# A change to a kernel

A Trainium2 kernel in raw Bass. Each change is traced through the code before it is run; then its result is given, and at the end why.

## The inputs

From the reference program:

~~~python
kernel_name = 'mk_seq_postln_d2_jaxref_r8_5dfd17'
~~~

The reference program's inputs, by name, type and shape:

~~~text
L0_attn_x: float32 [2, 1024, 128]
L0_attn_basis_q: float32 [32, 128]
L0_attn_phase_q: float32 [128, 32]
L0_attn_amp_q: float32 [128, 32]
L0_attn_basis_k: float32 [32, 128]
L0_attn_phase_k: float32 [128, 32]
L0_attn_amp_k: float32 [128, 32]
L0_attn_basis_v: float32 [32, 128]
L0_attn_phase_v: float32 [128, 32]
L0_attn_amp_v: float32 [128, 32]
L0_attn_basis_o: float32 [32, 128]
L0_attn_phase_o: float32 [128, 32]
L0_attn_amp_o: float32 [128, 32]
L0_ffn_router_w: float32 [128, 8]
L0_ffn_w1: float32 [8, 128, 512]
L0_ffn_b1: float32 [8, 512]
L0_ffn_w2: float32 [8, 512, 128]
L0_ffn_b2: float32 [8, 128]
L0_ffn_sw1: float32 [128, 512]
L0_ffn_sb1: float32 [512]
L0_ffn_sw2: float32 [512, 128]
L0_ffn_sb2: float32 [128]
L1_attn_W_in: float32 [128, 512]
L1_attn_conv_w: float32 [256, 1, 4]
L1_attn_conv_b: float32 [256]
L1_attn_W_x: float32 [256, 40]
L1_attn_W_dt: float32 [8, 256]
L1_attn_b_dt: float32 [256]
L1_attn_A_log: float32 [256, 16]
L1_attn_D: float32 [256]
L1_attn_W_out: float32 [256, 128]
L1_ffn_cn_w1: float32 [128, 128]
L1_ffn_cn_b1: float32 [128]
L1_ffn_cn_w2: float32 [128, 64]
L1_ffn_cn_b2: float32 [64]
L1_ffn_cn_w3: float32 [64, 32]
L1_ffn_cn_b3: float32 [32]
L1_ffn_cn_w4: float32 [32, 1]
L1_ffn_cn_b4: float32 [1]
L1_ffn_gc_w1: float32 [128, 64]
L1_ffn_gc_b1: float32 [64]
L1_ffn_gc_w2: float32 [64, 32]
L1_ffn_gc_b2: float32 [32]
L1_ffn_gc_w3: float32 [32, 1]
L1_ffn_gc_b3: float32 [1]
L1_ffn_adaptive_range: float32 [1]
~~~

## The kernel

This version passes the check below. Parts that the changes do not touch are left out, as marked.

~~~python
from contextlib import ExitStack
import concourse.bass as bass
from concourse import mybir
F32 = mybir.dt.float32
BF16 = mybir.dt.bfloat16
I32 = mybir.dt.int32
ALU = mybir.AluOpType
ACT = mybir.ActivationFunctionType
AX = mybir.AxisListType.X
P = 128
B, L, C = 2, 1024, 128
NTOK = B * L
NT = NTOK // P
CH = 512
NCH = NTOK // CH
HEADS, HD, HARM = 16, 8, 32
UNITS = B * HEADS
ROWS = 9 * HD
TOP = 8 * HD
UNIT_LOADED, TWIN_LOADED = 6 * 16, 4 * 16
ALL_UNITS = UNITS // 4 * UNIT_LOADED
KT = L // P
SCALE = HD ** -0.5
EPS = 1e-5
TWO_PI = 6.283185307179586
PI_HI = 6.28125
PI_MID = 0.0019350051879882812
PI_LO = TWO_PI - PI_HI - PI_MID
ROUND = 12582912.0
EXP, FF, CAP = 8, 512, 640
FT, ST = FF // P, CAP // P
SLOTS = EXP * CAP
SHARED_SCALE = 0.1
EXP_FLOOR = -87.3
GATE_EPS = 1.1920929e-07
DIN, ST_N, TAPS, RANK = 256, 16, 4, 8
DT = DIN // P
# ... lines 38 to 43 stand in the diff
ARENA = 33 * 1024
B1_ROW, SB1_ROW, CONVB_ROW, BDT_ROW, D_ROW, CNB1_ROW, BROWS = 0, 32, 36, 38, 40, 42, 43
NPROB = 4
ITEMS, T_AT = 17, 4
MAXT_READ = 16 + T_AT + 1
LAST_READ = 16 + ITEMS + ITEMS * (UNITS - 2) + 1
class Chain:
    def __init__(self, eng, sem):
        self.eng, self.sem, self.n = eng, sem, 0
    def __call__(self, ins):
        self.mark(ins)
        self.wait()
    def mark(self, ins):
        ins.then_inc(self.sem, 1)
        self.n += 1
        return ins
    def wait(self):
        self.eng.wait_ge(self.sem, self.n)
def build(nc, a, out):
    ctx = ExitStack()
    with ctx:
        def sb(name, shape, dt=F32):
            return ctx.enter_context(nc.sbuf_tensor(name, shape, dt))
        def sem(name):
            return ctx.enter_context(nc.semaphore(name))
        def dram(name, shape, dt=F32):
            return nc.dram_tensor(name, shape, dt, kind="Internal").ap()
        pair = [ctx.enter_context(nc.psum_tensor(f"pair{i}", [P, 2 * CH], F32)) for i in range(4)]
        bank = [pair[i // 2][:, (i % 2) * CH:(i % 2 + 1) * CH] for i in range(8)]
        ring_bank, pv_bank, st_pair = bank[0:3], bank[3], pair[2:4]
        q_parts_d = dram("q_parts_d", [UNITS, 3, HD, L], BF16)
        k_parts_d = dram("k_parts_d", [UNITS, HD, 3, L], BF16)
# ... lines 76 to 82 stand in the diff
        ident = sb("ident", [P, P])
        ident_b = sb("ident_b", [P, P], BF16)
        xnum = sb("xnum", [P, NT, C + 1])
        xres = xnum[:, :, 0:C]
        xT = sb("xT", [P, NTOK])
        wph = sb("wph", [P, 4, HARM])
        wam = sb("wam", [P, 4, HARM])
        wtmp = sb("wtmp", [P, 3, P])
        basis = sb("basis", [P, C])
        wcosT = sb("wcosT", [P, P])
        weff = sb("weff", [P, 4, C])
        expand = sb("expand", [P, B * 4, P])
        AR = sb("arena", [P, ARENA])
        used = [0]
        def ar(nfloat):
            at = used[0]
            used[0] += nfloat
            assert used[0] <= ARENA, used[0]
            return AR[:, at:at + nfloat]
        q_split = ar(3 * NTOK // 2).bitcast(BF16).rearrange("p (a n) -> p a n", a=3)
        k_split = ar(3 * NTOK // 2).bitcast(BF16).rearrange("p (a n) -> p a n", a=3)
        resid = ar(NTOK).rearrange("p (c n) -> p c n", c=4)
        vtok = ar(NT * HEADS * HD).rearrange("p (b h k d) -> p b h k d", b=B, h=HEADS, k=KT)
        qbuf = ar(4 * L // 2).bitcast(BF16).rearrange("p (s n) -> p s n", s=4)
        kbuf = ar(4 * L // 2).bitcast(BF16).rearrange("p (s n) -> p s n", s=4)
        q2 = ar(4 * L // 2).bitcast(BF16).rearrange("p (s n) -> p s n", s=4)
        k2 = ar(4 * CH // 2).bitcast(BF16).rearrange("p (s n) -> p s n", s=4)
        probs = ar(NPROB * L).rearrange("p (s n) -> p s n", s=NPROB)
        vst = ar(2 * KT * 32).rearrange("p (s k m) -> p s k m", s=2, k=KT)
        pvs = ar(2 * CH).rearrange("p (s n) -> p s n", s=2)
        mx = ar(2 * 16).rearrange("p (s t h) -> p s t h", s=2, t=KT)
        rowmax = ar(2 * 8).rearrange("p (s n) -> p s n", s=2)
        neg1 = ar(8)
# ... lines 116 to 129 left out
        xeT = ar(2 * CAP).rearrange("p (s n) -> p s n", s=2)
        hT = ar(FT * CAP).rearrange("p (f n) -> p f n", f=FT)
        yer = ar(2 * ST * C).rearrange("p (s t c) -> p s t c", s=2, t=ST)
        hsT = ar(2 * FT * CH).rearrange("p (s f n) -> p s f n", s=2, f=FT)
        sw1 = sb("sw1", [P, FF])
        sw2 = sb("sw2", [P, FT, C])
        sb2 = sb("sb2", [P, C])
        b2all = sb("b2all", [P, EXP, C])
        rw = sb("rw", [P, EXP])
        before = sb("before", [P, P], BF16)
        ones_b = sb("ones_b", [P, P], BF16)
        rank = sb("rank", [P, EXP, NT])
        first = sb("first", [P, EXP, NT])
        carry = sb("carry", [P, EXP * NT])
        spill = sb("spill", [P, NT])
        R = {n: sb("r_" + n, [P, EXP, NT]) for n in ("lg", "ls", "ex", "gates", "t1", "t2")}
        RW = {n: sb("rw_" + n, [P, 2, EXP, NT]) for n in ("mask", "incl", "pos", "keep", "t")}
        mask_b = sb("mask_b", [P, 2, EXP, NT], BF16)
        rt = sb("rt", [P, 6, NT])
        rt2 = sb("rt2", [P, 6, 2, NT])
        cap1 = sb("cap1", [P, EXP])
        slot_i = sb("slot_i", [P, 2, NT], I32)
        slot_n = sb("slot_n", [P, EXP, ST])
        second = sb("second", [P, EXP, ST])
        vacant = sb("vacant", [P, EXP, ST])
        number = sb("number", [P, 2, ST])
        vrow = sb("vrow", [P, ST])
        back_i = sb("back_i", [P, 2, ST], I32)
        used[0] = 0
        uu = ar(B * DT * L).rearrange("p (g n) -> p g n", g=B * DT)
        delta = ar(B * DT * L).rearrange("p (g n) -> p g n", g=B * DT)
        du = ar(B * DT * L).rearrange("p (g n) -> p g n", g=B * DT)
        gate = ar(B * DT * L).rearrange("p (g n) -> p g n", g=B * DT)
# ... lines 163 to 168 stand in the diff
        Bs = ar(HRING * L).rearrange("p (s n) -> p s n", s=HRING)
        used[0] = ring0
        sp_w = ar(4 * L).rearrange("p (s n) -> p s n", s=4)
        bc_r = ar(NTOK)
        bc_p2 = ar(NTOK // 2).bitcast(BF16)
        used[0] = ring0 + 2 * HRING * L
        b_rows = ar(NTOK)
        dA_pair, c_pair, y_pair = (pair[0], pair[2]), pair[1], pair[3]
        used[0] = 0
        m1 = ar(NTOK).rearrange("p (c n) -> p c n", c=NCH)
        m2 = ar(2 * CH).rearrange("p (g n) -> p g n", g=2)
        m3 = ar(CH)
        tf = ar(NTOK).rearrange("p (c n) -> p c n", c=NCH)
        tw_in = ar(NTOK).rearrange("p (c n) -> p c n", c=NCH)
        tw_s = ar(NTOK).rearrange("p (c n) -> p c n", c=NCH)
        base = ar(NTOK).rearrange("p (c n) -> p c n", c=NCH)
        prod = ar(NTOK).rearrange("p (c n) -> p c n", c=NCH)
        U_PAIR, GATE_PAIR, DELTA_PAIR, BC_PAIR = (0, 1, 0, 3), (2, 3, 2, 2), (0, 3, 2, 0), (1, 1)
        win = sb("win", [P, 2 * DIN])
        convw = sb("convw", [P, DT, TAPS])
        wx = sb("wx", [P, DT, RANK + 2 * ST_N])
        wx3 = sb("wx3", [P, DT, 104])
        wdt = sb("wdt", [P, DIN])
        alog = sb("alog", [P, DT, ST_N])
        wout = sb("wout", [P, DT, C])
        sel = sb("sel", [96, 2 * ST_N, P], BF16)
        cw1, cw2, cw3, cw4 = (sb(f"cw{j + 1}", [P, n]) for j, n in enumerate((P, P // 2, P // 4, 1)))
        cb2, cb3, cb4 = sb("cb2", [P, 1]), sb("cb3", [P, 1]), sb("cb4", [P, 1])
        gw = [sb(f"gw{j}", sh) for j, sh in ((1, [P, 64]), (2, [64, 32]), (3, [32, 1]))]
        gb1, gb2, gb3 = sb("gb1", [64, 1]), sb("gb2", [32, 1]), sb("gb3", [P, 1])
        w4b, gw3b = sb("w4b", [P, P]), sb("gw3b", [32, P])
        rng = sb("rng", [P, 1])
        sgn = sb("sgn", [P, 1])
# ... lines 202 to 206 left out
        def one(tile, g):
            return tile[:, bass.ds(g, 1), :].rearrange("p o n -> p (o n)")
        S = {}
        def s_(name):
            if name not in S:
                S[name] = sem(name)
            return S[name]
# ... lines 214 to 229 left out
        def _(sp):
# ... lines 231 to 234 left out
            for row, n, src in ((B1_ROW, 32, a["L0_ffn_b1"].rearrange("e (f p) -> (e f) p", p=P)),
# ... lines 236 to 240 left out
                sp.dma_start(brow[row:row + n, :], src).then_inc(s_("brow_loaded"), 16)
            sp.dma_start(sw1[:, :], a["L0_ffn_sw1"]).then_inc(s_("ffn_loaded"), 16)
            sp.dma_start(sw2[:, :, :], a["L0_ffn_sw2"].rearrange("(f p) c -> p f c", p=P)).then_inc(s_("ffn_loaded"), 16)
            sp.dma_start(sb2[:, :], bass.AP(tensor=a["L0_ffn_sb2"].tensor, offset=0, ap=[[0, P], [1, C]]))\
                .then_inc(s_("ffn_loaded"), 16)
            sp.dma_start(b2all[:, :, :], bass.AP(tensor=a["L0_ffn_b2"].tensor, offset=0, ap=[[0, P], [C, EXP], [1, C]]))\
# ... lines 247 to 249 left out
            for dst, src in ((win[:, :], a[m + "W_in"]),
                             (convw[:, :, :], bass.AP(tensor=a[m + "conv_w"].tensor, offset=0, ap=[[TAPS, P], [P * TAPS, DT], [1, TAPS]])),
# ... lines 252 to 255 left out
                sp.dma_start(dst, src).then_inc(s_("mixer_loaded"), 16)
            def column(t):
                return t.rearrange("(p o) -> p o", o=1)
            def everywhere(t):
                return bass.AP(tensor=t.tensor, offset=0, ap=[[0, P], [1, 1]])
            for dst, src in [(cw1[:, :], a[f + "cn_w1"]), (cw2[:, :], a[f + "cn_w2"])] + \
# ... lines 262 to 269 left out
                sp.dma_start(dst, src).then_inc(s_("net_loaded"), 16)
            def store_parts(b):
                sp.wait_ge(s_("split_done"), 4 * b + 2)
                for part in range(3):
                    sp.dma_start(bass.AP(tensor=q_parts_d.tensor, offset=(b * HEADS * 3 + part) * HD * L,
# ... lines 275 to 277 left out
                sp.dma_start(bass.AP(tensor=k_parts_d.tensor, offset=b * HEADS * HD * 3 * L, ap=[[3 * L, P], [1, 3 * L]]),
# ... lines 279 to 282 left out
            def load_unit(u, slot):
                for dst, parts, at, ap in (
# ... lines 285 to 290 left out
                    sp.dma_start(dst, bass.AP(tensor=parts.tensor, offset=u * HD * 3 * L + at, ap=ap))\
# ... lines 292 to 295 left out
            def load_heads(u, n, loaded):
                row, b = (u % HEADS) * HD, u // HEADS
                for par in range(2):
                    src = bass.AP(tensor=head_out_d.tensor, offset=(u * 2 + par) * (HD + 1) * L,
                                  ap=[[2 * (HD + 1) * L, n], [L, HD], [1, L]])
                    sp.dma_start(o_par[row:row + n * HD, par, b * L:(b + 1) * L], src).then_inc(s_(loaded), 16)
            def load_dens(b, loaded):
                for par in range(2):
                    src = bass.AP(tensor=head_out_d.tensor, offset=((b * HEADS * 2 + par) * (HD + 1) + HD) * L,
                                  ap=[[L // 4, 4], [2 * (HD + 1) * L, HEADS], [1, L // 4]])
                    sp.dma_start(den[64 * b:64 * b + 64, par, :], src).then_inc(s_(loaded), 16)
            def store_head(u, s, pars=range(2)):
                sp.wait_ge(s_("pv_copied"), u + 2)
                for par in pars:
                    for qh in range(2):
                        g = 2 * par + qh
                        dst = bass.AP(tensor=head_out_d.tensor, offset=((u * 2 + par) * (HD + 1)) * L + qh * CH,
# ... lines 313 to 351 left out
            load_dens(1, "den_loaded1")
            load_heads(UNITS - 4, 4, "o_loaded1")
            def load_weights(e, s):
                sp.dma_start(w1r[:, s, :], bass.AP(tensor=a["L0_ffn_w1"].tensor, offset=e * C * FF, ap=[[FF, C], [1, FF]]))\
                    .then_inc(s_(f"expert_loaded{s}"), 16)
                sp.dma_start(w2r[:, s, :, :], bass.AP(tensor=a["L0_ffn_w2"].tensor, offset=e * FF * C,
                                                      ap=[[C, P], [P * C, FT], [1, C]])).then_inc(s_(f"expert_loaded{s}"), 16)
            def load_slots(e, s):
                sp.dma_start(xer[:, s, :, :], bass.AP(tensor=slot_x_d.tensor, offset=e * CAP * (C + 1),
                                                      ap=[[C + 1, P], [P * (C + 1), ST], [1, C + 1]]))\
                    .then_inc(s_(f"slots_loaded{s}"), 16)
            sp.wait_ge(s_("onorm_ready"), 4)
            for e in range(2):
                load_weights(e, e)
            sp.wait_ge(s_("scattered"), 2 * NT * 16)
            for e in range(2):
                load_slots(e, e)
            def expert_io(i, s):
                e = 2 * i + s
                sp.wait_ge(s_("xeT_done"), e + 1)
                sp.wait_ge(s_("number_kept"), e + 1)
                load_slots(e + 2, s)
                sp.wait_ge(s_("ye_ready"), e + 2)
                load_weights(e + 2, s)
            with sp.Fori(0, EXP // 2 - 1) as i:
                for s in range(2):
                    expert_io(i, s)
            for s in range(2):
                sp.wait_ge(s_(f"ye_stored{s}"), EXP // 2 * ST * 16)
            for gi in range(4):
                for w in range(2):
                    sp.dma_start(picked[:, w, 4 * gi:4 * gi + 4, :],
                                 picked_d[w * NTOK + gi * CH:w * NTOK + (gi + 1) * CH, :].rearrange("(t p) c -> p t c", p=P))\
# ... lines 385 to 398 stand in the diff
                    sp.dma_start(tw_in[dst:dst + 64, 2 * h:2 * h + 2, :].rearrange("p c n -> p (c n)"),
                                 xT[src:src + 64, h * L:(h + 1) * L]).then_inc(s_(f"loaded{h}"), 16)
            for i in range(CYCLES):
                for h in range(B):
                    twist(i, h)
            for gi in range(4):
                sp.wait_ge(s_("x4_ready"), 4 * gi + 4)
                sp.dma_start(out[gi // 2, (gi % 2) * CH:(gi % 2 + 1) * CH, :].rearrange("(t p) c -> p t c", p=P),
                             xres[:, 4 * gi:4 * gi + 4, :]).then_inc(s_("out_stored"), 16)
            sp.wait_ge(s_("out_stored"), 4 * 16)
        @block.gpsimd
        def _(pool):
            g = nc.gpsimd
            ch = Chain(pool, s_("pool_chain"))
            ch(g.memset(ident[:], 0.0))
            g.affine_select(out=ident[:], in_=ident[:], compare_op=ALU.not_equal, fill=1.0, base=0,
                            pattern=[[-1, P]], channel_multiplier=1).then_inc(s_("ident_ready"), 1)
            ch(g.iota(xnum[:, :, C:C + 1].rearrange("p t o -> p (t o)"), pattern=[[P, NT]], base=1, channel_multiplier=1,
                      allow_small_or_imprecise_dtypes=True))
            pool.wait_ge(s_("args_ready"), 1)
            for buf in (qbuf, kbuf):
                ch.mark(g.memset(buf[64:96, :, :].bitcast(F32), 0.0))
            ch.wait()
            g.memset(kbuf[96:99, :, :], 1.0).then_inc(s_("qk_cleared"), 1)
            pool.wait_ge(s_("qk_cleared"), 1)
            ch(g.memset(ident_b[:], 0.0))
            ch(g.affine_select(out=ident_b[:], in_=ident_b[:], compare_op=ALU.not_equal, fill=1.0, base=0,
                               pattern=[[-1, P]], channel_multiplier=1))
            ch.mark(g.memset(neg1[:, :], -1.0))
            ch(g.memset(vst[:, :, :, :], 0.0))
            ch(g.memset(vst[:, :, :, HD:HD + 1], 1.0))
            def stage_v(u, s):
                src = vtok[:, :, :, :, :].rearrange("p b h k d -> p (b h) k d")
                return g.tensor_copy(vst[:, s, :, 0:HD], src[:, bass.ds(u, 1), :, :].rearrange("p o k d -> p (o k) d"))
            def load_twin(u, slot):
                for dst, parts, at, ap in (
# ... lines 435 to 438 left out
                    pool.dma_start(dst, bass.AP(tensor=parts.tensor, offset=u * HD * 3 * L + at, ap=ap))\
# ... lines 440 to 486 left out
            def clear_sel(q):
                ch(g.affine_select(out=sel[:], in_=sel[:], compare_op=ALU.not_equal, fill=1.0, base=-32 * q,
                                   pattern=[[-1, 2 * ST_N], [0, P]], channel_multiplier=1))
# ... lines 490 to 528 left out
            for w in range(2):
                pool.wait_ge(s_("slot_ready"), w + 1)
                for t in range(NT):
                    g.indirect_dma_start(out=slot_x_d[:, :], out_offset=bass.IndirectOffsetOnAxis(ap=slot_i[:, w, t:t + 1], axis=0),
                                         in_=xnum[:, t, :], in_offset=None).then_inc(s_("scattered"), 16)
            def scatter_y(s, k):
                g.indirect_dma_start(out=picked_d[:, :],
                                     out_offset=bass.IndirectOffsetOnAxis(ap=back_i[:, s, k:k + 1], axis=0),
# ... lines 537 to 539 left out
                pool.wait_ge(s_("ye_ready"), 2 * i + s + 2)
                pool.sem_inc(s_("pool_waited"), 1)
                for k in range(ST):
                    scatter_y(s, k)
                pool.wait_ge(s_(f"ye_stored{s}"), ST * 16 * (i + 1))
                pool.sem_inc(s_("ye_left"), 1)
            with pool.Fori(0, EXP // 2 - 1) as i:
                for s in range(2):
                    scatter_expert(i, s)
            scatter_expert(EXP // 2 - 1, 0)
            pool.wait_ge(s_("back_ready"), EXP + 1)
            for k in range(ST):
                pool.wait_ge(s_("ye_ready"), EXP + 1 + k)
                scatter_y(1, k)
            for gi in range(1, 4):
                pool.wait_ge(s_("first_scaled"), gi)
                ag = acc[:, 4 * gi:4 * gi + 4, :]
                g.tensor_tensor(ag, ag, picked[:, 0, 4 * gi:4 * gi + 4, :], ALU.add).then_inc(s_("first_added"), 1)
            pool.wait_ge(s_("mixer_loaded"), 6 * 16)
            for k in range(3):
                ch.mark(g.tensor_copy(wx3[:, :, 32 * k:32 * k + 32], wx[:, :, RANK:RANK + 2 * ST_N]))
            g.tensor_copy(wx3[:, :, 96:104], wx[:, :, 0:RANK]).then_inc(s_("wx3_ready"), 1)
            ch.wait()
            pool.wait_ge(s_("wx3_ready"), 1)
            def small_term(q):
                pool.wait_ge(s_("sp_ln"), q + 1)
                pool.wait_ge(s_("sp_c"), q + 1)
                g.tensor_tensor(sp_l[:, q, :], sp_l[:, q, :], du[:, q, :], ALU.subtract).then_inc(s_("sp_small"), 1)
            small_term(0)
            pool.wait_ge(s_("bc_ready"), B)
            def finish_delta(q):
                pool.wait_ge(s_("sp_small"), q + 1)
                g.tensor_tensor(delta[:, q, :], delta[:, q, :], sp_l[:, q, :], ALU.add).then_inc(s_("later_terms"), 1)
# ... lines 573 to 578 stand in the diff
            for k in range(SCANS):
                q, n = k // ST_N, k % ST_N
                if q > 0 and n == 0:
                    pool.wait_ge(s_("later_terms"), 2 * q)
                pool.wait_ge(s_(f"b_spread{k % HRING}"), 16 * (k // HRING + 1))
                if k >= HRING:
# ... lines 585 to 590 stand in the diff
                    finish_delta(q + 1)
                if q + 1 < B * DT and n == 8:
                    finish_du(q + 1)
        @block.scalar
        def _(act):
            sc = nc.scalar
            ch = Chain(act, s_("act_chain"))
            for b in range(B):
                act.dma_start(xres[:, b * 8:b * 8 + 8, :],
                              a["L0_attn_x"][b].rearrange("(t p) c -> p t c", p=P)).then_inc(s_("x_loaded"), 16)
            for j, n in enumerate("qkvo"):
                act.dma_start(basis[32 * j:32 * j + 32, :], a[f"L0_attn_basis_{n}"]).then_inc(s_("basis_loaded"), 16)
            act.wait_ge(s_("args_ready"), 1)
            sc.activation(wtmp[:, 1, :], wtmp[:, 0, :], ACT.Sin).then_inc(s_("sin_done"), 1)
            for c in range(0, NCH, 2):
                act.wait_ge(s_("xT_done"), c + 1)
                sc.copy(xT[:, c * CH:(c + 1) * CH], bank[c][:, :]).then_inc(s_("xT_copied_a"), 1)
            n = 0
            for b in range(B):
                for w, split in ((0, q_split), (1, k_split)):
                    for c in (2 * b, 2 * b + 1):
                        act.wait_ge(s_("qk_done"), n + 1)
                        sc.copy(split[:, 0, c * CH:(c + 1) * CH], bank[4 * w + c][:, :]).then_inc(s_("part1_done"), 1)
                        act.wait_ge(s_("resid_done"), n + 1)
                        sc.copy(split[:, 1, c * CH:(c + 1) * CH], resid[:, n % 4, :]).then_inc(s_("part2_done"), 1)
                        n += 1
            for c in range(NCH):
                act.wait_ge(s_("v_done"), c + 1)
                b, t0 = c // 2, 4 * (c % 2)
                sc.copy(vtok[:, b, :, t0:t0 + 4, :].rearrange("p h k d -> p k h d"),
                        bank[c][:, :].rearrange("p (k h d) -> p k h d", k=4, h=HEADS)).then_inc(s_("v_copied"), 1)
            act.wait_ge(s_("constants_ready"), 1)
            for k in range(4):
# ... lines 624 to 628 left out
            def exps(G, kt, w):
                act.wait_ge(s_("st_done"), G + 2)
                act.wait_ge(s_("probs_free"), G + 1)
                sc.activation(probs[:, kt % NPROB, :], st_pair[kt % 2][:, :], ACT.Exp, scale=SCALE)\
# ... lines 633 to 636 left out
            def unit(i, s, last):
# ... lines 638 to 644 left out
                sc.copy(pvs[:, s % 2, :], pv_bank).then_inc(s_("pv_copied"), 1)
                if last and s == 3:
                    act.wait_ge(s_("pv_copied"), UNITS + 1)
                    for qh in range(2):
                        dst = bass.AP(tensor=head_out_d.tensor, offset=(u * 2 + 1) * (HD + 1) * L + qh * CH,
# ... lines 650 to 656 left out
            for b in range(B):
                for gi in (2 * b, 2 * b + 1):
                    act.wait_ge(s_("ln_var"), gi + 1)
                    sc.activation(lnv[:, 4 * gi:4 * gi + 4, 1], lnv[:, 4 * gi:4 * gi + 4, 1], ACT.Sqrt).then_inc(s_("ln_sqrt"), 1)
                for c in (2 * b, 2 * b + 1):
                    act.wait_ge(s_("xT_done"), 1 * NCH + c + 1)
                    sc.copy(xT[:, c * CH:(c + 1) * CH], bank[c][:, :]).then_inc(s_("x_turned"), 1)
            act.wait_ge(s_("biasT_ready"), 1)
            act.wait_ge(s_("logits_shifted"), 1)
            sc.activation(R["ex"][:, :, :], R["ls"][:, :, :], ACT.Exp).then_inc(s_("gate_exp"), 1)
            for c in range(NCH):
                if c >= 2:
                    act.wait_ge(s_("shared_done"), c - 1)
                for f in range(FT):
                    act.wait_ge(s_("shared_up"), c * FT + f + 1)
                    sc.activation(hsT[:, c % 2, f, :], bank[f][:, :], ACT.Silu, bias=biasT[:, SB1_ROW + f:SB1_ROW + f + 1])\
                        .then_inc(s_("shared_act"), 1)
            def expert_act(i, s):
                e = 2 * i + s
                act.wait_ge(s_("ye_done"), e + 1)
                for f in range(FT):
                    act.wait_ge(s_("up_done"), FT * e + f + 1)
                    sc.activation(hT[:, f, :].rearrange("p (h n) -> p h n", h=2),
                                  pair[1 + f % 2][:, :].rearrange("p (h n) -> p h n", h=2)[:, :, 0:CAP // 2],
                                  ACT.Silu, bias=biasT[:, bass.ds(FT * e + f, 1)]).then_inc(s_("up_act"), 1)
            with act.Fori(0, EXP // 2) as i:
                for s in range(2):
                    expert_act(i, s)
            act.wait_ge(s_("mask_ready"), 3)
            for gi in range(1, 4):
                act.wait_ge(s_(f"picked{gi}"), 2 * 16)
                for tt in range(4 * gi, 4 * gi + 4):
                    ins = sc.activation(picked[:, 0, tt, :], picked[:, 0, tt, :], ACT.Identity, scale=rt2[:, 4, 0, tt:tt + 1])
                ins.then_inc(s_("first_scaled"), 1)
            def copy_x2T(c):
                act.wait_ge(s_("xT_done"), 2 * NCH + c + 1)
                sc.copy(xT[:, c * CH:(c + 1) * CH], bank[c][:, :]).then_inc(s_("x_turned"), 1)
            for gi in range(4):
                act.wait_ge(s_("ln_var"), 4 + gi + 1)
                sc.activation(lnv[:, 4 * gi:4 * gi + 4, 1], lnv[:, 4 * gi:4 * gi + 4, 1], ACT.Sqrt).then_inc(s_("ln_sqrt"), 1)
                if gi >= 2:
                    copy_x2T(gi - 2)
            def last_tap(q):
                d = q % DT
                act.wait_ge(s_("u_in_done"), q + 1)
                sc.activation(uu[:, q, :], pair[U_PAIR[q]][:, :], ACT.Identity, bias=biasT[:, CONVB_ROW + d:CONVB_ROW + d + 1],
                              scale=convw[:, d, TAPS - 1:TAPS]).then_inc(s_("last_tap"), 1)
            def silu_gate(q):
                act.wait_ge(s_("gate_done"), q + 1)
                sc.activation(gate[:, q, :], pair[GATE_PAIR[q]][:, :], ACT.Silu).then_inc(s_("gate_ready"), 1)
            def silu_u(q):
                act.wait_ge(s_("taps_done"), q + 1)
                sc.activation(uu[:, q, :], uu[:, q, :], ACT.Silu).then_inc(s_("u_ready"), 1)
            def bc_part1(b):
# ... lines 711 to 717 stand in the diff
                sl = slice(b * L, (b + 1) * L)
                sc.copy(bc_p2[0:96, sl], bc_r[0:96, sl]).then_inc(s_("bc_2"), 1)
            def exp_abs(q):
                act.wait_ge(s_("delta_done"), q + 1)
                bias = biasT[:, BDT_ROW + q % 2:BDT_ROW + q % 2 + 1]
                sc.activation(sp_l[:, q, :], pair[DELTA_PAIR[q]][:, :], ACT.Abs, bias=bias).then_inc(s_("sp_abs"), 1)
                act.wait_ge(s_("sp_abs"), q + 1)
                sc.activation(du[:, q, :], sp_l[:, q, :], ACT.Exp, scale=-1.0).then_inc(s_("sp_exp"), 1)
            last_tap(0)
            copy_x2T(2)
            copy_x2T(3)
            silu_gate(0)
            last_tap(1)
            silu_u(0)
            silu_gate(1)
            last_tap(2)
            silu_gate(2)
            silu_u(1)
            last_tap(3)
            silu_u(2)
            bc_part1(0)
            silu_gate(3)
            silu_u(3)
            bc_part2(0)
            act.wait_ge(s_("rate_step"), 1)
            sc.activation(alog[:, :, :], alog[:, :, :], ACT.Exp).then_inc(s_("rate_step"), 1)
            exp_abs(0)
            bc_part1(1)
            exp_abs(1)
            exp_abs(2)
            bc_part2(1)
            exp_abs(3)
            for q in range(B * DT):
                act.wait_ge(s_("sp_exp"), q + 1)
                act.wait_ge(s_("sp_w_ready"), q + 1)
                sc.activation(sp_l[:, q, :], sp_w[:, q, :], ACT.Ln).then_inc(s_("sp_ln"), 1)
            act.wait_ge(s_("rate_step"), 3)
            sc.activation(rt[:, 5, :], rt[:, 0, :], ACT.Exp)
            act.wait_ge(s_("sp_relu"), B * DT)
            for k in range(SCANS):
                q, n = k // ST_N, k % ST_N
                if q == 0 and n == 0:
                    act.wait_ge(s_("first_terms"), 1)
                if q > 0 and n == 0:
                    act.wait_ge(s_("later_terms"), 2 * q - 1)
                if k >= 2:
                    act.wait_ge(s_("h_ready"), k - 1)
                sc.activation(dA_pair[k % 2][:, :], delta[:, q, :], ACT.Exp, scale=alog[:, q % DT, n:n + 1])\
                    .then_inc(s_("dA_ready"), 1)
            def copy_x3T(c):
                act.wait_ge(s_("xT_done"), 3 * NCH + c + 1)
                sc.copy(xT[:, c * CH:(c + 1) * CH], bank[c][:, :]).then_inc(s_("state_ready"), 1)
            for gi in range(4):
                act.wait_ge(s_("ln_var"), 8 + gi + 1)
                sc.activation(lnv[:, 4 * gi:4 * gi + 4, 1], lnv[:, 4 * gi:4 * gi + 4, 1], ACT.Sqrt).then_inc(s_("ln_sqrt"), 1)
# ... lines 773 to 777 left out
            def global_act(n, dst, src, function, bias, scale=1.0):
                act.wait_ge(s_("global_mm"), n + 1)
                sc.activation(dst, src, function, bias=bias, scale=scale).then_inc(s_("global_act"), 1)
            def gelu1(i, h, k):
                act.wait_ge(s_(f"net_mm{h}"), NET_STEPS * i + k + 1)
                sc.activation(m1[:, 2 * h + k, :], bank[2 * h + k][:, :], ACT.Gelu, bias=biasT[:, CNB1_ROW:CNB1_ROW + 1])\
                    .then_inc(s_(f"net_act{h}"), 1)
            def gelu2(i, h):
                act.wait_ge(s_(f"net_mm{h}"), NET_STEPS * i + 3)
                sc.activation(m2[:, h, :], bank[4 + h][:, :], ACT.Gelu, bias=cb2[:, :]).then_inc(s_(f"net_act{h}"), 1)
            def gelu3(i, h):
                rows = slice(64 * h, 64 * h + 64)
                act.wait_ge(s_(f"net_mm{h}"), NET_STEPS * i + 4)
                sc.activation(m3[rows, :], bank[6][rows, :], ACT.Gelu, bias=cb3[rows, :]).then_inc(s_(f"net_act{h}"), 1)
            def tanh(i, h):
                for k in range(2):
                    act.wait_ge(s_(f"net_mm{h}"), NET_STEPS * i + 4 + k + 1)
                    act.wait_ge(s_("state_ready"), NCH * i + 2 * h + 2)
                    sc.activation(tf[:, 2 * h + k, :], bank[2 * h + k][:, :], ACT.Tanh, bias=cb4[:, :], scale=0.5)\
# ... lines 797 to 819 left out
            for gi in range(4):
                act.wait_ge(s_("ln_var"), 12 + gi + 1)
                sc.activation(lnv[:, 4 * gi:4 * gi + 4, 1], lnv[:, 4 * gi:4 * gi + 4, 1], ACT.Sqrt).then_inc(s_("ln_sqrt"), 1)
        @block.vector
        def _(dve):
# ... lines 825 to 881 left out
            def normalise(b, dens, spread_banks):
                rows, sl = slice(64 * b, 64 * b + 64), slice(b * L, (b + 1) * L)
# ... lines 884 to 887 left out
                ch(v.tensor_tensor(o_par[:, 0, sl], o_par[:, 0, sl], o_par[:, 1, sl], ALU.add))
# ... lines 889 to 933 left out
            def place(w):
# ... lines 935 to 950 left out
            place(0)
# ... lines 952 to 963 left out
            place(1)
# ... lines 965 to 989 left out
            def expert_out(e, s, i, last=False):
# ... lines 991 to 1005 left out
                v.tensor_tensor(yer[:, s, :, :], pair[3][:, 0:CAP].rearrange("p (t c) -> p t c", t=ST),
                                b2all[:, bass.ds(e, 1), :].to_broadcast([P, ST, C]), ALU.add).then_inc(s_("ye_ready"), 1)
# ... lines 1008 to 1044 left out
            def bc_rest(b):
                sl = slice(b * L, (b + 1) * L)
                dve.wait_ge(s_("bc_1"), 2 * b + 2)
                v.tensor_tensor(bc_r[0:96, sl], pair[BC_PAIR[b]][0:96, :], bc_parts[0:96, sl], ALU.subtract)\
                    .then_inc(s_("bc_rest"), 1)
            def bc_split(b):
                sl = slice(b * L, (b + 1) * L)
                dve.wait_ge(s_("bc_2"), b + 1)
                dve.wait_ge(s_("bc_rest"), b + 1)
                ch(v.tensor_copy(bc_parts[32:64, sl], bc_p2[32:64, sl]))
                v.tensor_tensor(bc_parts[64:96, sl], bc_r[64:96, sl], bc_p2[64:96, sl], ALU.subtract)\
                    .then_inc(s_("bc_ready"), 1)
            def log_terms(q):
                bias = biasT[:, BDT_ROW + q % 2:BDT_ROW + q % 2 + 1]
                dve.wait_ge(s_("sp_abs"), q + 1)
                v.tensor_scalar(delta[:, q, :], pair[DELTA_PAIR[q]][:, :], bias, 0.0, ALU.add, ALU.max)\
                    .then_inc(s_("sp_relu"), 1)
                dve.wait_ge(s_("sp_exp"), q + 1)
                v.tensor_scalar(sp_w[:, q, :], du[:, q, :], 1.0, None, ALU.add).then_inc(s_("sp_w_ready"), 1)
                dve.wait_ge(s_("sp_w_ready"), q + 1)
                v.scalar_tensor_tensor(du[:, q, :], sp_w[:, q, :], -1.0, du[:, q, :], ALU.add, ALU.subtract)\
                    .then_inc(s_("sp_c"), 1)
            for q in range(B * DT):
                other_taps(q)
            bc_rest(0)
            bc_split(0)
            log_terms(0)
            dve.wait_ge(s_("rate_step"), 2)
            v.tensor_scalar(alog[:, :, :], alog[:, :, :], -1.0, None, ALU.mult).then_inc(s_("rate_step"), 1)
            bc_rest(1)
            log_terms(1)
            log_terms(2)
            bc_split(1)
            log_terms(3)
            dve.wait_ge(s_("sp_relu"), B * DT)
            dve.wait_ge(s_("sp_small"), 1)
            v.tensor_tensor(delta[:, 0, :], delta[:, 0, :], sp_l[:, 0, :], ALU.add).then_inc(s_("first_terms"), 1)
            dve.wait_ge(s_("first_terms"), 1)
            v.tensor_tensor(du[:, 0, :], delta[:, 0, :], uu[:, 0, :], ALU.mult).then_inc(s_("first_terms"), 1)
            dve.wait_ge(s_("sp_ln"), B * DT)
            def scan(k):
# ... lines 1086 to 1097 stand in the diff
                d = q % DT
                dve.wait_ge(s_("y_added"), ST_N * (q + 1))
                v.scalar_tensor_tensor(uu[:, q, :], uu[:, q, :], biasT[:, D_ROW + d:D_ROW + d + 1], y_pair[:, :],
                                       ALU.mult, ALU.add).then_inc(s_("y_read"), 1)
                dve.wait_ge(s_("y_read"), q + 1)
                v.tensor_tensor(gate[:, q, :], gate[:, q, :], uu[:, q, :], ALU.mult).then_inc(s_("y_ready"), 1)
            scan(0)
# ... lines 1105 to 1111 stand in the diff
            dve.wait_ge(s_("net_loaded"), NET_LOADS * 16)
            ch.mark(v.tensor_copy(gw3b[:, :], gw[2][:, 0:1].to_broadcast([32, P])))
            ch.mark(v.tensor_copy(w4b[:, :], cw4[:, 0:1].to_broadcast([P, P])))
            ch(v.tensor_scalar(cb4[:, :], cb4[:, :], 0.5, None, ALU.mult))
            ch(v.tensor_scalar(gb3[:, :], gb3[:, :], 0.5, None, ALU.mult))
            for gi in range(4):
                dve.wait_ge(s_("mixer_out"), gi + 1)
                xg = xres[:, 4 * gi:4 * gi + 4, :]
                ch(v.tensor_tensor(xg, xg, bank[gi][:, :].rearrange("p (t c) -> p t c", t=4), ALU.add))
                ln_start(dve, v, ch, 4 * gi, 4)
                if gi > 0:
                    ln_end(dve, v, ch, 4 * gi - 4, 4, 8 + gi, "x3_ready")
            ln_end(dve, v, ch, 12, 4, 12, "x3_ready")
            for b in range(B):
                dve.wait_ge(s_("state_ready"), 2 * b + 2)
                ch(v.tensor_reduce(gmean[:, 0, b:b + 1], xT[:, b * L:(b + 1) * L], AX, ALU.add))
            v.tensor_scalar(gmean[:, 1, :], gmean[:, 0, :], 1.0 / L, None, ALU.mult).then_inc(s_("mean_ready"), 1)
            ch(v.tensor_scalar(c_in[:, 3, 0:1], rng[:, :], sgn[:, :], 0.3, ALU.mult, ALU.mult))
            dve.wait_ge(s_("global_act"), 3)
            ch(v.tensor_scalar(c_in[:, 0, :], gf[:, :], 0.7, None, ALU.mult))
            ch(v.tensor_scalar(c_in[:, 1, :], c_in[:, 0, :], rng[:, :], 0.1, ALU.mult, ALU.add))
            ch(v.tensor_scalar(c_in[:, 2, :], c_in[:, 1, :], sgn[:, :], None, ALU.mult))
            def half(tile, h):
                return tile[:, 2 * h:2 * h + 2, :].rearrange("p c n -> p (c n)")
            def steady(i, h):
                dve.wait_ge(s_(f"loaded{h}"), ALL_UNITS + 32 * (i + 1))
                dve.wait_ge(s_("state_ready"), NCH * i + 2 * h + 2)
                ch.mark(v.scalar_tensor_tensor(half(base, h), half(tw_in, h), c_in[:, 2, h:h + 1], xT[:, h * L:(h + 1) * L],
                                               ALU.mult, ALU.add))
            def update(i, h):
                for k in range(2):
                    c = 2 * h + k
                    dve.wait_ge(s_(f"net_act{h}"), NET_STEPS * i + 4 + k + 1)
# ... lines 1145 to 1168 left out
        def _(pe):
# ... lines 1170 to 1428 left out
            x2_T(2)
            x2_T(3)
            gate_in(0)
            pe.wait_ge(s_("x_turned"), NCH + 4)
            u_in(1)
            gate_in(1)
            pe.wait_ge(s_("taps_done"), 1)
            u_in(2)
            pe.wait_ge(s_("gate_ready"), 1)
            gate_in(2)
            pe.wait_ge(s_("gate_ready"), 2)
            u_in(3)
            pe.wait_ge(s_("wx3_ready"), 1)
            pe.wait_ge(s_("taps_done"), 2)
            bc(0)
            pe.wait_ge(s_("gate_ready"), 3)
            gate_in(3)
            pe.wait_ge(s_("taps_done"), 3)
            delta_in(0)
            pe.wait_ge(s_("bc_rest"), 1)
            bc(1)
            pe.wait_ge(s_("taps_done"), 4)
            delta_in(1)
            pe.wait_ge(s_("gate_ready"), 4)
            delta_in(2)
            pe.wait_ge(s_("sp_relu"), 1)
            delta_in(3)
            pe.wait_ge(s_("bc_ready"), B)
            pe.wait_ge(s_("sp_relu"), B * DT)
            def spread_c(k):
                at = k // (DT * ST_N) * L
                for h in range(2):
                    ins = t.matmul(c_pair[:, h * CH:(h + 1) * CH], sel[:, ST_N + k % ST_N, :],
# ... lines 1462 to 1484 stand in the diff
                        last = t.matmul(bank[c][:, k * P:(k + 1) * P], gate[:, DT * (c // 2) + d, at:at + P], wout[:, d, :],
                                        start=d == 0, stop=d == DT - 1)
                last.then_inc(s_("mixer_out"), 1)
            for c in range(NCH):
                pe.wait_ge(s_("x3_ready"), 4 * c + 4)
                for k in range(4):
                    last = t.transpose(bank[c][:, k * P:(k + 1) * P], xres[:, 4 * c + k, :], ident[:])
                last.then_inc(s_("xT_done"), 1)
            pe.wait_ge(s_("net_loaded"), NET_LOADS * 16)
            def global_layer(n, w, src, dst):
                if n:
                    pe.wait_ge(s_("global_act"), n)
                else:
                    pe.wait_ge(s_("mean_ready"), 1)
                t.matmul(dst, w, src, start=True, stop=True).then_inc(s_("global_mm"), 1)
            def layer1(i, h, k):
                c = 2 * h + k
                pe.wait_ge(s_("state_ready"), NCH * i + c + 1)
                t.matmul(bank[c][:, :], cw1[:, :], xT[:, c * CH:(c + 1) * CH], start=True, stop=True)\
                    .then_inc(s_(f"net_mm{h}"), 1)
            def layer2(i, h):
                for k in range(2):
                    pe.wait_ge(s_(f"net_act{h}"), NET_STEPS * i + k + 1)
                    last = t.matmul(bank[4 + h][64 * k:64 * k + 64, :], cw2[:, :], m1[:, 2 * h + k, :], start=True, stop=True)
                last.then_inc(s_(f"net_mm{h}"), 1)
            def layer3(i, h):
                pe.wait_ge(s_(f"net_act{h}"), NET_STEPS * i + 3)
                for k in range(2):
                    at = 32 * (2 * h + k)
                    last = t.matmul(bank[6][at:at + 32, :], cw3[64 * k:64 * k + 64, :], m2[64 * k:64 * k + 64, h, :],
                                    start=True, stop=True)
                last.then_inc(s_(f"net_mm{h}"), 1)
# ... lines 1517 to 1571 left out
~~~

## The check

Each version is built for the chip and then run in the instruction-level simulator with its race detector on. The run must end, and the outputs must be finite and agree with the reference within bounds. A version can fail by a data race, a semaphore race, a deadlock, NaN or inf, wrong values, a read of memory that it has not written, or a refusal by the build. The simulator fills memory that was never written with NaN and refuses most reads of bytes that still belong to an earlier tile.

## Change 1, to the kernel above

~~~diff
--- before.py
+++ after.py
@@ -38,6 +38,14 @@
 SCANS = B * DT * ST_N
 HRING = 4
 LOG_RATE_MAX = 80.0
+POOL_WEIGHED = [k for k in range(B * DT * ST_N) if k % 4 == 2 and k // ST_N * ST_N + 2 != k or k == SCANS - 14]
+DVE_WEIGHED = [k for k in range(B * DT * ST_N) if k not in POOL_WEIGHED]
+def y_order():
+    order = list(range(SCANS))
+    for k in POOL_WEIGHED:
+        order[k], order[k + 1] = k + 1, k
+    return order
+Y_ORDER = y_order()
 CYCLES = 3
 NET_LOADS = 22
 NET_STEPS = 6
@@ -76,7 +84,7 @@
         head_out_d = dram("head_out_d", [UNITS, 2, HD + 1, L])
         slot_x_d = dram("slot_x_d", [SLOTS + NTOK, C + 1])
         picked_d = dram("picked_d", [2 * NTOK + SLOTS, C])
-        b_rows_d = dram("b_rows_d", [B, ST_N, L])
+        b_rows_d = dram("b_rows_d", [B, 2 * ST_N, L])
         brow = sb("brow", [BROWS, P])
         biasT = sb("biasT", [P, BROWS])
         zero = sb("zero", [P, SLOTS // P // 4 * (C + 1)])
@@ -163,6 +171,7 @@
         bc_parts = ar(NTOK // 2).bitcast(BF16)
         low = xT[:, :]
         sp_l = ar(4 * L).rearrange("p (s n) -> p s n", s=4)
+        Cs = sp_l[:, 0, :]
         ring0 = used[0]
         hh = ar(HRING * L).rearrange("p (s n) -> p s n", s=HRING)
         dBu = ar(HRING * L).rearrange("p (s n) -> p s n", s=HRING)
@@ -385,14 +394,22 @@
                         .then_inc(s_(f"picked{gi}"), 16)
             for b in range(B):
                 sp.wait_ge(s_("bc_1"), 2 * b + 1)
-                sp.dma_start(b_rows_d[b], b_rows[0:ST_N, b * L:(b + 1) * L]).then_inc(s_("b_rows_stored"), 16)
+                sp.dma_start(b_rows_d[b], b_rows[0:2 * ST_N, b * L:(b + 1) * L]).then_inc(s_("b_rows_stored"), 16)
+            def row_at(k, first_row):
+                return (k // (DT * ST_N) * 2 * ST_N + first_row + k % ST_N) * L
             sp.wait_ge(s_("b_rows_stored"), B * 16)
             for k in range(SCANS):
                 if k >= HRING:
                     sp.wait_ge(s_("dBu_ready"), k - HRING + 1)
-                b, n = k // (DT * ST_N), k % ST_N
-                sp.dma_start(Bs[:, k % HRING, :], bass.AP(tensor=b_rows_d.tensor, offset=(b * ST_N + n) * L, ap=[[0, P], [1, L]]))\
+                sp.dma_start(Bs[:, k % HRING, :], bass.AP(tensor=b_rows_d.tensor, offset=row_at(k, 0), ap=[[0, P], [1, L]]))\
                     .then_inc(s_(f"b_spread{k % HRING}"), 16)
+                if k - 2 in POOL_WEIGHED:
+                    m = POOL_WEIGHED.index(k - 2)
+                    sp.wait_ge(s_("first_terms"), 1)
+                    if m > 0:
+                        sp.wait_ge(s_("hp_ready"), m)
+                    sp.dma_start(Cs[:, :], bass.AP(tensor=b_rows_d.tensor, offset=row_at(k - 2, ST_N), ap=[[0, P], [1, L]]))\
+                        .then_inc(s_("c_spread"), 16)
             def twist(i, h):
                 sp.wait_ge(s_("state_ready"), NCH * i + 2 * h + 2)
                 for dst, src in ((0, 64), (64, 0)):
@@ -573,6 +590,11 @@
             def finish_du(q):
                 pool.wait_ge(s_("later_terms"), 2 * q - 1)
                 g.tensor_tensor(du[:, q, :], delta[:, q, :], uu[:, q, :], ALU.mult).then_inc(s_("later_terms"), 1)
+            def weigh(k):
+                m = POOL_WEIGHED.index(k)
+                pool.wait_ge(s_("c_spread"), 16 * (m + 1))
+                pool.wait_ge(s_("h_ready"), k + 1)
+                g.tensor_tensor(hh[:, k % HRING, :], hh[:, k % HRING, :], Cs[:, :], ALU.mult).then_inc(s_("hp_ready"), 1)
             pool.wait_ge(s_("first_terms"), 2)
             pool.wait_ge(s_("sp_relu"), B * DT)
             pool.wait_ge(s_("u_ready"), B * DT)
@@ -585,6 +607,8 @@
                     pool.wait_ge(s_("h_ready"), k - HRING + 1)
                 g.tensor_tensor(dBu[:, k % HRING, :], du[:, q, :], Bs[:, k % HRING, :], ALU.mult)\
                     .then_inc(s_("dBu_ready"), 1)
+                if k - 2 in POOL_WEIGHED:
+                    weigh(k - 2)
                 if q + 1 < B * DT and n == 3:
                     small_term(q + 1)
                 if q + 1 < B * DT and n == 5:
@@ -711,7 +735,7 @@
                 act.wait_ge(s_("bc_done"), b + 1)
                 sl, src = slice(b * L, (b + 1) * L), pair[BC_PAIR[b]]
                 sc.copy(low[96:96 + RANK, sl], src[96:96 + RANK, :]).then_inc(s_("low_ready"), 1)
-                sc.copy(b_rows[0:ST_N, sl], src[0:ST_N, :]).then_inc(s_("bc_1"), 1)
+                sc.copy(b_rows[0:2 * ST_N, sl], src[0:2 * ST_N, :]).then_inc(s_("bc_1"), 1)
                 sc.copy(bc_parts[0:96, sl], src[0:96, :]).then_inc(s_("bc_1"), 1)
             def bc_part2(b):
                 act.wait_ge(s_("bc_rest"), b + 1)
@@ -1086,12 +1110,12 @@
                 dve.wait_ge(s_("dA_ready"), k + 1)
                 dve.wait_ge(s_("dBu_ready"), k + 1)
                 if k >= HRING:
-                    dve.wait_ge(s_("y_added"), k - HRING + 1)
+                    dve.wait_ge(s_("y_added"), Y_ORDER.index(k - HRING) + 1)
                 v.tensor_tensor_scan(hh[:, k % HRING, :], dA_pair[k % 2][:, :], dBu[:, k % HRING, :], 0.0, ALU.mult, ALU.add)\
                     .then_inc(s_("h_ready"), 1)
             def weigh(k):
                 dve.wait_ge(s_("h_ready"), k + 1)
-                dve.wait_ge(s_("c_ready"), k + 1)
+                dve.wait_ge(s_("c_ready"), DVE_WEIGHED.index(k) + 1)
                 v.tensor_tensor(hh[:, k % HRING, :], hh[:, k % HRING, :], c_pair[:, :], ALU.mult)\
                     .then_inc(s_("hc_ready"), 1)
             def finish_y(q):
@@ -1105,7 +1129,8 @@
             for k in range(SCANS):
                 if k + 1 < SCANS:
                     scan(k + 1)
-                weigh(k)
+                if k not in POOL_WEIGHED:
+                    weigh(k)
                 if k >= ST_N and k % ST_N == 1:
                     finish_y(k // ST_N - 1)
             finish_y(B * DT - 1)
@@ -1462,23 +1487,27 @@
                                    bc_parts[0:96, at + h * CH:at + (h + 1) * CH], start=True, stop=True)
                 ins.then_inc(s_("c_ready"), 1)
             def add_y(k):
-                n = k % ST_N
-                if n == 0 and k > 0:
+                place = Y_ORDER.index(k) % ST_N
+                if place == 0 and k > 0:
                     pe.wait_ge(s_("y_read"), k // ST_N)
                 for h in range(2):
                     ins = t.matmul(y_pair[:, h * CH:(h + 1) * CH], ident[:], hh[:, k % HRING, h * CH:(h + 1) * CH],
-                                   start=n == 0, stop=n == ST_N - 1)
+                                   start=place == 0, stop=place == ST_N - 1)
                 ins.then_inc(s_("y_added"), 1)
             spread_c(0)
-            for k in range(SCANS):
-                pe.wait_ge(s_("hc_ready"), k + 1)
-                if k + 1 < SCANS:
-                    spread_c(k + 1)
+            for k in Y_ORDER:
+                if k in POOL_WEIGHED:
+                    pe.wait_ge(s_("hp_ready"), POOL_WEIGHED.index(k) + 1)
+                else:
+                    j = DVE_WEIGHED.index(k) + 1
+                    pe.wait_ge(s_("hc_ready"), j)
+                    if j < len(DVE_WEIGHED):
+                        spread_c(DVE_WEIGHED[j])
                 add_y(k)
             for c in range(NCH):
                 pe.wait_ge(s_("y_ready"), DT * (c // 2) + DT)
                 pe.wait_ge(s_("h_ready"), SCANS)
-                pe.wait_ge(s_("hc_ready"), SCANS)
+                pe.wait_ge(s_("hc_ready"), len(DVE_WEIGHED))
                 for k in range(4):
                     at = (c % 2) * CH + k * P
                     for d in range(DT):
~~~

### Trace

1. The hunks, in order.
- Constants: adds `POOL_WEIGHED`, `DVE_WEIGHED` and `Y_ORDER`, index lists over `SCANS` = 2·2·16 = 64.
- `b_rows_d` grows from 16 to 32 rows per batch.
- `Cs` becomes an alias of `sp_l[:, 0, :]`.
- SP: stores 32 rows, uses `row_at` for the B rows, and loads C rows into `Cs`. New semaphore `c_spread`; new waits on `first_terms` and `hp_ready`.
- Pool: new `weigh(k)`, which reads `Cs`, rewrites `hh[k % 4]` and increments `hp_ready`; it is called in the scan loop when `k - 2 in POOL_WEIGHED`.
- ACT: copies `src[0:32]` of the PSUM pair into `b_rows`.
- DVE: the scan waits on `Y_ORDER.index(k - HRING) + 1`; `weigh` counts `c_ready` by `DVE_WEIGHED`; the Pool indices are skipped.
- PE: `add_y` runs in `Y_ORDER`, with start and stop by place, and waits on `hp_ready` or `hc_ready`; the final `hc_ready` wait is `len(DVE_WEIGHED)`.

2. The lists by hand. The condition parses as `(k % 4 == 2 and k//16*16 + 2 != k) or k == 50`. The residue gives 2, 6, 10, 14, 18, 22, ..., 58, 62. The second clause removes 2, 18, 34 and 50, and the last puts 50 back. So `POOL_WEIGHED` = 6, 10, 14, 22, 26, 30, 38, 42, 46, 50, 54, 58, 62, which is 13 entries; for 62 the test is 48 + 2 = 50, not 62, so it stays. `DVE_WEIGHED` has 51. `Y_ORDER` swaps each entry with its successor: ..., 5, 7, 6, 8, ..., 15, 14, ..., 61, 63, 62. No swap crosses a 16-block, since 14/15 and 62/63 lie inside theirs.

3. Does the C row hold the right data? `wx3[:, :, 32k:32k+32]` is copied from `wx[:, :, RANK:RANK + 2*ST_N]`, so PSUM rows 0 to 15 are B and 16 to 31 are C. `row_at(6, 16)` = (0 + 16 + 6)·1024, and `row_at(38, 16)` = (32 + 16 + 6)·1024. Both land on batch b, C row n of the `[B, 32, L]` tensor. The ACT copy starts at partition 0 on both sides. The store waits `bc_1` at 2b + 1, and the increment that meets it is the `b_rows` copy's own. The reads of `b_rows_d` follow `b_rows_stored` at 32. The addresses and values agree.

4. Is `sp_l[:, 0, :]` dead when `Cs` is first written? Its writers are `exp_abs(0)`, the Ln and `small_term(0)`; its last reader is `v.tensor_tensor(delta[:, 0, :], delta[:, 0, :], sp_l[:, 0, :], ...)`, which makes the first `first_terms` increment. SP waits `first_terms` ≥ 1 before the load, and DVE had waited `sp_small` ≥ 1, so the earlier writers are behind it. Pool's later `finish_delta(q)` reads slots 1 to 3 only. The alias is clean.

5. Reuse of `Cs`. At SP k = 12, m = 1, the load waits `hp_ready` ≥ 1, which `weigh(6)` raises upon completion. Each load's count is reached alone: the next one is not issued until the previous weighing ended, and that weighing waited `c_spread` at 16·(m+1). No two loads share the semaphore in flight, which is what the Trainium skill's DMA page asks in its semaphore section. Closed by `sp.wait_ge(s_("hp_ready"), m)`.

6. Reuse of `hh`. `scan(10)` writes slot 2, last used by k = 6. It waits `y_added` ≥ `Y_ORDER.index(6) + 1` = 8, and PE's eighth `add_y` is k = 6, itself behind `hp_ready` ≥ 1. `scan(11)` waits 7, which is k = 7's place. Pool's in-place multiply waits `h_ready` ≥ k + 1 and is a single-partition-range elementwise operation in SBUF, legal for GpSimd; no PSUM operand is given to it. No overlap is left open.

7. `c_pair` under the new order. After `hc_ready` for k = 5, j = 6 and `DVE_WEIGHED[6]` = 7, so `spread_c(7)` overwrites only after DVE read C for 5. DVE's `weigh(7)` waits `c_ready` ≥ 7, the seventh spread. The counts match the list positions.

8. Does a block boundary block? At k = 17 DVE runs `scan(18)`, which waits `y_added` ≥ index(14) + 1 = 16. PE's places 14 and 15 are k = 15 (DVE, weighed already) and k = 14. Pool runs `weigh(14)` at its k = 16 after `dBu(16)`, which needs `h_ready` ≥ 13. SP loads that C row at its k = 16 after `hp_ready` ≥ 2. Then PE's k = 16 issues `spread_c(17)` before `add_y(16)` waits `y_read` ≥ 1, so DVE reaches `weigh(17)` and `finish_y(0)`. It drains. The k = 50 case: Pool weighs it at k = 52; SP loads with m = 9 after `hp_ready` ≥ 9, from k = 46 at Pool's k = 48. It drains also.

9. The last trip: who weighs k = 62? Pool's loop is `for k in range(SCANS)`, with `if k - 2 in POOL_WEIGHED: weigh(k - 2)`. At k = 63 the argument is 61, which is not in the list. Index 62 would need k = 64, which the loop never reaches. The printed Pool lines after the loop body go straight from `finish_du(q + 1)` to `@block.scalar`, so no tail call exists. SP has the same lag: its last tested value is 61, then comes `def twist`, so the C row for 62 is never loaded either. `hp_ready` therefore ends at 12.

10. Could DVE do it instead? Its line is `if k not in POOL_WEIGHED: weigh(k)`, so 62 is skipped. PE's last entry of `Y_ORDER` is 62, a member of `POOL_WEIGHED`, and it executes `pe.wait_ge(s_("hp_ready"), POOL_WEIGHED.index(62) + 1)` = 13. Increments are 12: 6, 10, 14, 22, 26, 30, 38, 42, 46, 50, 54, 58. The wait is never met, and no other printed line increments `hp_ready`.

11. What follows from it. PE never runs `add_y(62)`, so `y_added` stops at 63. DVE's `finish_y(3)` waits `y_added` ≥ 64 and stops. The mixer output, the later `x3_ready` steps and SP's `x4_ready` waits all stay behind it.

12. Remaining places. `hc_ready` at `len(DVE_WEIGHED)` = 51 would be met. Start at place 0 and stop at place 15 are consistent, since place 0 is always k = 0, 16, 32 or 48. The arena does not grow: `Cs` is an alias. The larger `b_rows_d` is DRAM.

13. Weighing. The data ordering of the new accesses holds in every trip that runs, so no race is met on the way. The one fault is certain on every schedule: index 62 is assigned to Pool, but the two-step lag carries its weighing past the end of the loop, so PE waits for a thirteenth `hp_ready` that nobody gives. The forecast is a hang near the end of the scan phase.

Verdict before the run: it deadlocks (chance of passing: 2 in 100).

### Result

The version deadlocked.

~~~text
DeadlockException: Deadlock detected!
simulate(): machine quiescent with 27 timeline(s) still parked — deadlock:
  core 0 I-2480: parked on SemWait { wait: SyncWait { sync_type: semaphore, id: 198, ant_name: Some("ln_var"), wait_mode: sem_ge_imm, wait_value: Some(9), wait_reg: None }, receive_overhead_ns: 8 }
  core 0 I-4819: parked on SemWait { wait: SyncWait { sync_type: semaphore, id: 250, ant_name: Some("y_added"), wait_mode: sem_ge_imm, wait_value: Some(64), wait_reg: None }, receive_overhead_ns: 7 }
[cut]
~~~

## Trying a fix

Steps 9 to 11 found it: the message's `y_added` 64 is DVE's parked `finish_y(3)`, and `ln_var` 9 is ACT waiting behind it; the rest is cut. Index 62 must leave `POOL_WEIGHED`, since that one condition corrects SP, Pool, DVE and PE together, with 50 already substituted.

~~~diff
--- before.py
+++ after.py
@@ -39,5 +39,5 @@
 HRING = 4
 LOG_RATE_MAX = 80.0
-POOL_WEIGHED = [k for k in range(B * DT * ST_N) if k % 4 == 2 and k // ST_N * ST_N + 2 != k or k == SCANS - 14]
+POOL_WEIGHED = [k for k in range(B * DT * ST_N) if k % 4 == 2 and k + 2 < SCANS and k // ST_N * ST_N + 2 != k or k == SCANS - 14]
 DVE_WEIGHED = [k for k in range(B * DT * ST_N) if k not in POOL_WEIGHED]
 def y_order():
~~~

Pool now has 12 indices ending at 58, each reached by the two-step lag, so `hp_ready` ends at the 12 that PE needs. DVE gets 52, including 62, and `Y_ORDER` ends 61, 62, 63. All counts derive from the lists, and no space is added. The remaining risk is a fault in the left-out tail that the deadlock hid; the printed waits make that small. Chance of passing: 93 in 100.

The patched version passed the check.

The pass confirms that dropping index 62 lets the scan phase drain, and that no second fault was hidden behind the deadlock in the simulator; the patched version was not run on a chip. The patch cures the fault. It gives up Pool's weighing of 62, which returns to DVE, and keeps the other 12. Index 62 did not have to leave `POOL_WEIGHED`: a tail after the SP loop that loads its C row and one after the Pool loop that calls `weigh(62)` would also give the thirteenth increment. The lagging loops would need such a tail if an index above 61 were assigned again.

## Why change 1 failed

The rule comes from the code: a wait for at least a count is met only if the increments add up to that count. Before the change, DVE called `weigh(k)` in each trip of `for k in range(SCANS)`, so `hc_ready` received 64 increments and PE's largest wait on it was 64. A chip would hang too (not run), since the Trainium skill's page on debugging hangs lists unsatisfiable semaphore waits as a cause.

The trace in hindsight. The forecast was right: the version deadlocked near the end of the scan phase. Steps 9 and 10 decided it, and they hold. Step 11 foresaw the wait in `finish_y(3)` and the stuck mixer output.

The doubts about `Cs` reuse, the `hh` ring and the block boundaries were closed from printed lines. The patched version keeps those lines with the same first 12 entries, and its simulator pass agrees. No second fault was named, and none showed.

To carry over. When work for some loop indices moves to another engine that does it a fixed number of trips late, check that the last assigned index plus the lag is still inside that loop, or that a tail call follows; compare the total of increments with the largest wait.
